# A change to a kernel

A Trainium2 kernel in Tile for eight cores. Each change is traced through the code before it is run; then its result is given, and at the end why.

## The inputs

From the reference program:

~~~python
kernel_name = 'mk_decoder_postln_d1_seqx_r4_0fdf3f'
~~~

The reference program's inputs, by name, type and shape, before any split over the cores:

~~~text
x: bfloat16 [8, 512, 256]
ctx_512: bfloat16 [8, 1024, 128]
L0_attn_W_qkv: bfloat16 [256, 3072]
L0_attn_RF: bfloat16 [16, 64, 64]
L0_attn_W_out: bfloat16 [1024, 256]
L0_attn_b_out: bfloat16 [256]
L0_xattn_Wk: bfloat16 [256, 256]
L0_xattn_bk: bfloat16 [256]
L0_xattn_Wq: bfloat16 [256, 256]
L0_xattn_bq: bfloat16 [256]
L0_xattn_Wv: bfloat16 [256, 256]
L0_xattn_bv: bfloat16 [256]
L0_xattn_Wck: bfloat16 [128, 256]
L0_xattn_bck: bfloat16 [256]
L0_xattn_Wcq: bfloat16 [256, 256]
L0_xattn_bcq: bfloat16 [256]
L0_xattn_Wcv: bfloat16 [128, 256]
L0_xattn_bcv: bfloat16 [256]
L0_xattn_Wp: bfloat16 [256, 256]
L0_xattn_bp: bfloat16 [256]
L0_ffn_gate_w: bfloat16 [8, 256]
L0_ffn_gate_b: bfloat16 [8]
L0_ffn_w1: bfloat16 [8, 1024, 256]
L0_ffn_b1: bfloat16 [8, 1024]
L0_ffn_w2: bfloat16 [8, 256, 1024]
L0_ffn_b2: bfloat16 [8, 256]
~~~

## The kernel

This version passes the check below.

~~~python
from concourse import mybir
import concourse.bass as bass
from concourse.masks import make_identity
BF = mybir.dt.bfloat16
F32 = mybir.dt.float32
U32 = mybir.dt.uint32
I32 = mybir.dt.int32
ET = mybir.EngineType
AF = mybir.ActivationFunctionType
OP = mybir.AluOpType
AX = mybir.AxisListType
PSUM = bass.MemoryType.PSUM
def input_shard_spec():
    C = ("core_a", "core_b", "hbm")
    return {"x": (C, None, None), "ctx_512": (C, None, None)}
def kernel(tc, ins, outs):
    nc = tc.nc
    I = {k.replace("L0_", ""): v for k, v in ins.items()}
    V, S, G, T, SY = nc.vector, nc.scalar, nc.gpsimd, nc.tensor, nc.sync
    CH = [(0, 256), (256, 256)]
    DENSE = 1024
    with (
        tc.tile_pool(name="c", bufs=1) as cp,
        tc.tile_pool(name="w2", bufs=2) as wk,
        tc.tile_pool(name="pp", bufs=8) as ppool,
        tc.tile_pool(name="xp", bufs=3) as xpool,
        tc.tile_pool(name="sh", bufs=1) as shp,
        tc.tile_pool(name="psA", bufs=3, space=PSUM) as psA,
        tc.tile_pool(name="psP", bufs=1, space=PSUM) as psP,
        tc.tile_pool(name="psB", bufs=1, space=PSUM) as psB,
    ):
        def ct(shape, dt=BF, name=None):
            return cp.tile(shape, dt, name=name)
        def big():
            return psA.tile([128, 1024], F32, name="big")
        roomy = [True]
        def ff(dt=F32):
            sh = [128, 512] if dt == F32 else [128, 1024]
            if roomy[0]:
                return psA.tile(sh, dt, name="wide", tag="big")
            return psB.tile(sh, dt, name="one", tag="sm")
        def ffb():
            return ff(BF)
        def sm():
            return psB.tile([128, 512], F32, name="sm")
        def smb():
            return psB.tile([128, 1024], BF, name="smb", tag="sm")
        warm = cp.tile([128, 512], BF, name="warm")
        V.memset(warm[:], 0.0)
        rfbd = cp.tile([128, 8, 128], BF, name="rfbd", tag="rf")
        V.memset(rfbd[:], 0.0)
        W = I["attn_W_qkv"]
        wkT = shp.tile([128, 8, 256], BF, name="wkT", tag="s0")
        wqT = shp.tile([128, 8, 256], BF, name="wqT", tag="s1")
        SY.dma_start_transpose(out=wkT[:], in_=W[:, 1024:2048])
        rf = I["attn_RF"].rearrange("(j t) d r -> t d j r", t=2)
        SY.dma_start(out=rfbd[0:64, :, 0:64], in_=rf[0])
        SY.dma_start(out=rfbd[64:128, :, 64:128], in_=rf[1])
        xT = ct([128, 2, 512], name="xT")
        SY.dma_start_transpose(out=xT[:], in_=I["x"][0])
        xtok = ct([128, 4, 256], name="xtok")
        SY.dma_start(out=xtok[:], in_=I["x"][0].rearrange("(t p) d -> p t d", p=128))
        SY.dma_start_transpose(out=wqT[:], in_=W[:, 0:1024])
        wva = shp.tile([128, 2, 1024], BF, name="wva", tag="s2")
        SY.dma_start(out=wva[:], in_=W.rearrange("(k p) n -> p k n", p=128)[:, :, 2048:3072])
        wout = shp.tile([128, 8, 256], BF, name="wout", tag="s3")
        SY.dma_start(out=wout[:], in_=I["attn_W_out"].rearrange("(j p) n -> p j n", p=128))
        ctxT = ct([128, 1024], name="ctxT")
        SY.dma_start_transpose(out=ctxT[:].rearrange("p (o n) -> p o n", o=1), in_=I["ctx_512"][0])
        def bcast_row(name, n=256):
            t = ct([128, n], name="bc_" + name)
            G.dma_start(out=t[:], in_=I[name][None, :].to_broadcast([128, n]))
            return t
        def wload(name, kk):
            t = ct([128, kk, 256], name="w_" + name)
            SY.dma_start(out=t[:], in_=I[name].rearrange("(k p) n -> p k n", p=128))
            return t
        wck_, wcv_ = wload("xattn_Wck", 1), wload("xattn_Wcv", 1)
        wq_, wcq_, wk_, wv_ = wload("xattn_Wq", 2), wload("xattn_Wcq", 2), wload("xattn_Wk", 2), wload("xattn_Wv", 2)
        wp_ = wload("xattn_Wp", 2)
        bout = bcast_row("attn_b_out")
        brow = cp.tile([1, 3, 16, 32], BF, name="brow", tag="brw")
        V.memset(brow[:], 0.0)
        for (nm, si, o) in (("bck", 2, 16), ("bq", 0, 0), ("bcq", 0, 16), ("bk", 1, 0)):
            G.dma_start(out=brow[0:1, si, :, o:o + 16], in_=I["xattn_" + nm].rearrange("(o h d) -> o h d", o=1, d=16))
        bcvB, bvB, bpB = bcast_row("xattn_bcv"), bcast_row("xattn_bv"), bcast_row("xattn_bp")
        hsel = ct([16, 8, 128], name="hsel")
        G.memset(hsel[:], 1.0)
        G.affine_select(out=hsel[:], in_=hsel[:], compare_op=OP.is_ge, fill=0.0, base=0,
                        pattern=[[128, 8], [1, 128]], channel_multiplier=-64)
        G.affine_select(out=hsel[:], in_=hsel[:], compare_op=OP.is_ge, fill=0.0, base=63,
                        pattern=[[-128, 8], [-1, 128]], channel_multiplier=64)
        ident = ct([128, 128], name="ident")
        make_identity(nc, ident[:])
        causal = ct([128, 2, 128], name="causal")
        V.memset(causal[:], 1.0)
        G.affine_select(out=causal[:], in_=causal[:], compare_op=OP.is_ge, fill=0.0, base=0,
                        pattern=[[0, 2], [1, 128]], channel_multiplier=-1)
        ones = ct([128, 16], name="ones")
        V.memset(ones[:], 1.0)
        cst = ct([128, 4], F32, name="cst")
        V.memset(cst[:, 0:1], -0.5)
        ltri = ct([128, 128], name="ltri")
        V.memset(ltri[:], 1.0)
        G.affine_select(out=ltri[:], in_=ltri[:], compare_op=OP.is_gt, fill=0.0, base=0,
                        pattern=[[1, 128]], channel_multiplier=-1)
        allone = ct([128, 128], name="allone")
        V.memset(allone[:], 1.0)
        iotaw = ct([128, 256], name="iotaw")
        G.iota(iotaw[:], pattern=[[1, 256]], base=0, channel_multiplier=0, allow_small_or_imprecise_dtypes=True)
        iota8 = ct([128, 8], F32, name="iota8")
        G.iota(iota8[:], pattern=[[1, 8]], base=0, channel_multiplier=0, allow_small_or_imprecise_dtypes=True)
        gbB = bcast_row("ffn_gate_b", 8)
        gw = ct([8, 256], name="gw")
        G.dma_start(out=gw[:], in_=I["ffn_gate_w"][:, :])
        b2r = ct([8, 256], name="b2r")
        G.dma_start(out=b2r[:], in_=I["ffn_b2"][:, :])
        w1T, w2T = [None] * 8, [None] * 8
        def expert_loads():
            late = {5: ("s2", "s6"), 6: ("s3", "s4")}
            for e in range(8):
                if e in late:
                    w1T[e] = shp.tile([128, 2, 1024], BF, name="w1T%d" % e, tag=late[e][0])
                    w2T[e] = shp.tile([128, 8, 256], BF, name="w2T%d" % e, tag=late[e][1])
                elif e == 7:
                    wt7 = shp.tile([128, 2, 8, 256], BF, name="wt7", tag="s5")
                    w1T[e] = wt7[:, 0].rearrange("p (k a) b -> p k (a b)", k=2)
                    w2T[e] = wt7[:, 1]
                else:
                    w1T[e] = ct([128, 2, 1024], name="w1T%d" % e)
                    w2T[e] = ct([128, 8, 256], name="w2T%d" % e)
                SY.dma_start_transpose(out=w1T[e][:] if e < 7 else w1T[e], in_=I["ffn_w1"][e])
                SY.dma_start_transpose(out=w2T[e][:] if e < 7 else w2T[e], in_=I["ffn_w2"][e])
        wfk = shp.tile([128, 2, 1024], BF, name="wfk", tag="s4")
        wfq = shp.tile([128, 2, 1024], BF, name="wfq", tag="s6")
        phik = shp.tile([128, 4, 1024], BF, name="phik", tag="s5")
        phiq = shp.tile([128, 8, 512], BF, name="phiq", tag="s7")
        xb = ct([128, 4, 256], F32, name="xb")
        ks = ct([128, 8, 2], name="ks")
        V.memset(ks[:], 0.0)
        kvbd = cp.tile([128, 8, 128], BF, name="kvbd", tag="kvbd")
        V.memset(kvbd[:], 0.0)
        def burn(ps, cols):
            while cols > 0:
                n = min(cols, 512)
                T.matmul(ps[:, 0:n], warm[:, 0:128], warm[:, 0:n], start=True, stop=True)
                cols -= n
        def burn_pv(cols):
            burn(psP.tile([128, 512], F32, name="bn", tag="pv"), cols)
        def phik_tile(t, act):
            ps = big()
            for hf in range(2):
                for kk in range(2):
                    T.matmul(ps[:, hf * 512:hf * 512 + 512], xT[:, kk, t * 128:t * 128 + 128],
                             wfk[:, kk, hf * 512:hf * 512 + 512], start=kk == 0, stop=kk == 1)
            evac(act, phik[:, t], ps[:], True)
        def evac(act, dst, src, relu=False):
            if act:
                S.activation(dst, src, AF.Relu if relu else AF.Copy)
            elif relu:
                V.tensor_scalar(dst, src, 0.0, None, OP.max)
            else:
                V.tensor_copy(dst, src)
        def fuse(dst, wT, kk, act):
            ps = big()
            for j in range(8):
                T.matmul(ps[:, j * 128:j * 128 + 128], wT[:, j, kk * 128:kk * 128 + 128], rfbd[:, j, :], start=True, stop=True)
            evac(act, dst[:, kk], ps[:])
        def phiq_unit(jj, act):
            ps = big()
            for u in range(2):
                for kk in range(2):
                    T.matmul(ps[:, u * 512:u * 512 + 512], wfq[:, kk, (2 * jj + u) * 128:(2 * jj + u) * 128 + 128],
                             xT[:, kk, :], start=kk == 0, stop=kk == 1)
            evac(act, phiq[:, 2 * jj:2 * jj + 2], ps[:].rearrange("p (j n) -> p j n", j=2), True)
        def kct_unit(g, hf, ps, act):
            T.matmul(ps[:], wckp[:].rearrange("p h z -> p (h z)")[:, g * 128:g * 128 + 128],
                     ctxT[:, hf * 512:hf * 512 + 512], start=True, stop=True)
            if act:
                S.activation(KCT[:, g, hf * 512:hf * 512 + 512], ps[:], AF.Identity, bias=bcol[:, 2, g:g + 1])
            else:
                V.tensor_scalar(KCT[:, g, hf * 512:hf * 512 + 512], ps[:], bcol[:, 2, g:g + 1], None, OP.add)
        def vc_unit(k2, ps):
            for u in range(2):
                T.matmul(ps[:, u * 256:u * 256 + 256], ctxT[:, (k2 * 2 + u) * 128:(k2 * 2 + u) * 128 + 128], wcv_[:, 0, :], start=True, stop=True)
            S.copy(VC[:, k2 * 2:k2 * 2 + 2, :, 0:16], ps[:].rearrange("p (u h d) -> p u h d", u=2, d=16))
        def pvb():
            return psP.tile([128, 512], F32, name="pvx", tag="pv")
        def norm_mm():
            ps = ff()
            for t in range(4):
                for j in range(8):
                    T.matmul(ps[:, t * 16 + 2 * j:t * 16 + 2 * j + 2], phiq[:, j, t * 128:t * 128 + 128], ks[:, j, :],
                             start=True, stop=True)
            nrm = ct([128, 64], F32, name="nrm")
            V.tensor_scalar(nrm[:], ps[:, 0:64], 1e-6, None, OP.add)
            recb = ct([128, 64], name="recb")
            with nc.allow_low_precision("normaliser reciprocal rounded to bf16 as a matmul operand"):
                V.reciprocal(recb[:], nrm[:])
            return recb
        def x1_tile(t):
            ps = ff()
            for j in range(8):
                T.matmul(ps[:, 0:256], phiq[:, j, t * 128:t * 128 + 128], gm[0][:, j, :], start=j == 0, stop=j == 7)
            r = wk.tile([128, 256], F32, name="r1")
            V.tensor_tensor(r[:], ps[:, 0:256], xb[:, t], OP.add)
            mu, rs = stats(r[:], "a")
            x1b = wk.tile([128, 256], BF, name="x1b")
            V.tensor_scalar(x1b[:], r[:], mu, rs, OP.subtract, OP.mult)
            x1f = wk.tile([128, 256], F32, name="x1f")
            G.tensor_scalar(x1f[:], r[:], mu, rs, OP.subtract, OP.mult)
            G.tensor_tensor(x1p[:, t], x1f[:], bpB2[:], OP.add)
            return x1b
        def x1_turn(t, x1b, act):
            pt = ffb()
            for kk in range(2):
                T.transpose(pt[:, kk * 128:kk * 128 + 128], x1b[:, kk * 128:kk * 128 + 128], ident[:])
            evac(act, x1T[:, :, t * 128:t * 128 + 128], pt[:, 0:256].rearrange("p (k n) -> p k n", k=2))
        def qk_unit(lo, n, dst, wt, si, gg, alt):
            m = 512 // n
            ps = ff()
            for u in range(m):
                g = gg + u
                for kk in range(2):
                    T.matmul(ps[:, u * n:u * n + n], wt[:, kk].rearrange("p h z -> p (h z)")[:, g * 128:g * 128 + 128],
                             x1T[:, kk, lo:lo + n], start=kk == 0, stop=kk == 1)
            if alt:
                for u in range(m):
                    g = gg + u
                    S.activation(dst[:, g, lo:lo + n], ps[:, u * n:u * n + n], AF.Identity, bias=bcol[:, si, g:g + 1])
            else:
                V.tensor_tensor(dst[:, gg:gg + m, lo:lo + n], ps[:, 0:m * n].rearrange("p (g n) -> p g n", g=m),
                                bcol[:, si, gg:gg + m].unsqueeze(2).to_broadcast([128, m, n]), OP.add)
        def va_unit(lo, n, act):
            nt, t0 = n // 128, lo // 128
            ps = ff()
            for t in range(nt):
                for kk in range(2):
                    T.matmul(ps[:, t * 256:t * 256 + 256], x1T[:, kk, lo + t * 128:lo + t * 128 + 128], wv_[:, kk, :], start=kk == 0, stop=kk == 1)
            evac(act, VA[:, t0:t0 + nt, :, 0:16], ps[:, 0:256 * nt].rearrange("p (t h d) -> p t h d", t=nt, d=16))
        def value_bias():
            bs = ct([128, 256], name="bs")
            G.tensor_tensor(bs[:], bvB[:], bcvB[:], OP.add)
            pt = smb()
            for kk in range(2):
                T.transpose(pt[:, kk * 128:kk * 128 + 128], bs[:, kk * 128:kk * 128 + 128], ident[:])
            bt = ct([128, 2, 128], name="bt")
            V.tensor_copy(bt[:], pt[:, 0:256].rearrange("p (k n) -> p k n", k=2))
            ps = sm()
            for kk in range(2):
                T.matmul(ps[:, 0:256], bt[:, kk], wp_[:, kk, :], start=kk == 0, stop=kk == 1)
            V.tensor_tensor(bpB2[:], ps[:, 0:256], bpB[:], OP.add)
        def start_phase():
            for kk in range(2):
                fuse(wfk, wkT, kk, kk == 0)
            for t in range(4):
                G.tensor_tensor(xb[:, t], xtok[:, t], bout[:], OP.add)
            burn_pv(1024)
            for t in range(4):
                phik_tile(t, t % 2 == 0)
            fuse(wfq, wqT, 0, True)
            fuse(wfq, wqT, 1, False)
            bias_cols()
            kct_unit(0, 0, pvb(), True)
            at = shp.tile([128, 2, 1024], BF, name="at", tag="s0")
            for kk in range(2):
                ps = big()
                for hf in range(2):
                    for t in range(4):
                        T.matmul(ps[:, hf * 512:hf * 512 + 512], xtok[:, t, kk * 128:kk * 128 + 128],
                                 phik[:, t, hf * 512:hf * 512 + 512], start=t == 0, stop=t == 3)
                evac(kk == 0, at[:, kk], ps[:])
                phiq_unit(kk, kk == 1)
            ps = sm()
            for j in range(8):
                for t in range(4):
                    T.matmul(ps[:, j:j + 1], phik[:, t, j * 128:j * 128 + 128], ones[:, 0:1], start=t == 0, stop=t == 3)
            V.tensor_copy(ks[0:64, :, 0], ps[0:64, 0:8])
            V.tensor_copy(ks[64:128, :, 1], ps[64:128, 0:8])
            phiq_unit(2, False)
            for jj in range(2):
                ps = big()
                for u in range(4):
                    j = jj * 4 + u
                    for kk in range(2):
                        T.matmul(ps[:, u * 128:u * 128 + 128], wva[:, kk, j * 128:j * 128 + 128], at[:, kk, j * 128:j * 128 + 128],
                                 start=kk == 0, stop=kk == 1)
                pv3 = ps[:, 0:512].rearrange("p (j r) -> p j r", j=4)
                for q in range(2):
                    evac(jj == 0, kvbd[64 * q:64 * q + 64, jj * 4:jj * 4 + 4, 64 * q:64 * q + 64],
                         pv3[64 * q:64 * q + 64, :, 64 * q:64 * q + 64])
            phiq_unit(3, True)
            kct_unit(0, 1, pvb(), True)
            recb = norm_mm()
            Gm = shp.tile([128, 8, 256], BF, name="Gm", tag="s2")
            gm.append(Gm)
            for jj in range(2):
                ps = big()
                for u in range(4):
                    j = jj * 4 + u
                    T.matmul(ps[:, u * 256:u * 256 + 256], kvbd[:, j, :], wout[:, j, :], start=True, stop=True)
                evac(True, Gm[:, jj * 4:jj * 4 + 4], ps[:].rearrange("p (j n) -> p j n", j=4))
            pt = ffb()
            for t in range(4):
                T.transpose(pt[0:16, t * 128:t * 128 + 128], recb[:, t * 16:t * 16 + 16], ident[:])
            recT = ct([16, 512], name="recT")
            V.tensor_copy(recT[:], pt[0:16, 0:512])
            vc_unit(0, pvb())
            value_bias()
            for jj in range(4):
                ps = big()
                for u in range(2):
                    T.matmul(ps[:, u * 512:u * 512 + 512], hsel[:, 2 * jj + u, :], recT[:], start=True, stop=True)
                V.tensor_tensor(phiq[:, 2 * jj:2 * jj + 2], phiq[:, 2 * jj:2 * jj + 2], ps[:].rearrange("p (j n) -> p j n", j=2), OP.mult)
                if jj < 3:
                    vc_unit(jj + 1, pvb())
            x1s = [x1_tile(0), x1_tile(1)]
            burn_pv(512)
            x1_turn(0, x1s[0], False)
            x1s.append(x1_tile(2))
            x1_turn(1, x1s[1], True)
            x1s.append(x1_tile(3))
            lo, n = CH[0]
            k = 0
            for (dst, wt, si) in ((QT, wqq, 0), (KT, wkp, 1)):
                for gg in (0, 2):
                    qk_unit(lo, n, dst, wt, si, gg, k % 2 == 0)
                    k += 1
            va_unit(lo, n, True)
            x1_turn(2, x1s[2], True)
            x1_turn(3, x1s[3], True)
        gm = []
        bpB2 = ct([128, 256], F32, name="bpB2")
        wqq = ct([128, 2, 16, 32], name="wqq")
        wkp = ct([128, 2, 16, 32], name="wkp")
        wckp = ct([128, 16, 32], name="wckp")
        V.memset(wkp[:], 0.0)
        V.memset(wckp[:], 0.0)
        def hv(t):
            return t[:].rearrange("p k (h d) -> p (k h) d", d=16)
        G.tensor_copy(wckp[:, :, 16:32], hv(wck_))
        G.tensor_copy(wqq[:].rearrange("p k h z -> p (k h) z")[:, :, 0:16], hv(wq_))
        G.tensor_copy(wqq[:].rearrange("p k h z -> p (k h) z")[:, :, 16:32], hv(wcq_))
        G.tensor_copy(wkp[:].rearrange("p k h z -> p (k h) z")[:, :, 0:16], hv(wk_))
        x1p = ct([128, 4, 256], F32, name="x1p")
        x1T = ct([128, 2, 512], name="x1T")
        QT = shp.tile([128, 4, 512], BF, name="QT", tag="s0")
        KT = shp.tile([128, 4, 512], BF, name="KT", tag="s1")
        KCT = shp.tile([128, 4, 1024], BF, name="KCT", tag="kct")
        VC = ct([128, 8, 16, 32], name="VC")
        VA = ct([128, 4, 16, 32], name="VA")
        V.memset(VC[:], 0.0)
        V.memset(VA[:], 0.0)
        V.memset(VC[:, :, :, 16:17], 1.0)
        V.memset(VA[:, :, :, 16:17], 1.0)
        x2 = xb
        acc = xb
        x2h = cp.tile([128, 4, 256], BF, name="x2h", tag="rf")
        hTs = [ct([128, 8, 256], name="hT%d" % i) for i in range(2)]
        for h in hTs:
            G.memset(h[:], 0.0)
        xsT = ct([128, 2, 512], name="xsT")
        G.memset(xsT[:], 0.0)
        ysT = ct([128, 2, 512], name="ysT")
        ybs = [ct([128, 2, 256], name="yb%d" % i) for i in range(2)]
        for h in ybs:
            G.memset(h[:], 0.0)
        osb = cp.tile([128, 4, 256], BF, name="osb", tag="kvbd")
        gwT = ct([128, 2, 8], name="gwT")
        b1T = ct([128, 8, 8], F32, name="b1T")
        bcol = ct([128, 3, 4], F32, name="bcol")
        def bias_cols():
            ps = sm()
            for si in range(3):
                for g in range(4):
                    T.matmul(ps[:, si * 4 + g:si * 4 + g + 1], brow[0:1, si].rearrange("o h z -> o (h z)")[:, g * 128:g * 128 + 128],
                             ones[0:1, 0:1], start=True, stop=True)
            V.tensor_copy(bcol[:], ps[:, 0:12].rearrange("p (s g) -> p s g", s=3))
        def gate_cols():
            b1r = cp.tile([8, 1024], BF, name="b1r", tag="brw")
            G.dma_start(out=b1r[:], in_=I["ffn_b1"][:, :])
            ps = smb()
            for kk in range(2):
                T.transpose(ps[:, kk * 8:kk * 8 + 8], gw[:, kk * 128:kk * 128 + 128], ident[0:8, 0:8])
            for hb in range(8):
                T.transpose(ps[:, 16 + hb * 8:16 + hb * 8 + 8], b1r[:, hb * 128:hb * 128 + 128], ident[0:8, 0:8])
            V.tensor_copy(gwT[:], ps[:, 0:16].rearrange("p (k e) -> p k e", k=2))
            V.tensor_copy(b1T[:], ps[:, 16:80].rearrange("p (k e) -> p k e", k=8))
        def drain(g):
            for _ in g:
                pass
        def stats(r, sx):
            st = wk.tile([128, 6], F32, name="st" + sx)
            V.bn_stats(st[:], r)
            mv = wk.tile([128, 2], F32, name="mv" + sx)
            V.bn_aggr(mv[:], st[:])
            rs = wk.tile([128, 2], F32, name="rs" + sx)
            G.tensor_scalar(rs[:, 0:1], mv[:, 1:2], 1e-5, None, OP.add)
            G.tensor_tensor(rs[:, 1:2], rs[:, 0:1], cst[:, 0:1], OP.pow)
            return mv[:, 0:1], rs[:, 1:2]
        def attn2_chunk(lo, n, Qs, Ks, Qc, Kc, fill, ysb, steps):
            d0, nt = lo // 128, n // 128
            def pack(items):
                us, cur, tot = [], [], 0
                for (kt, q0, w) in items:
                    if tot + w > 512:
                        us.append((cur, tot))
                        cur, tot = [], 0
                    cur.append((kt, q0, w, tot))
                    tot += w
                us.append((cur, tot))
                return us
            cross = [(kt, 0, n) for kt in range(8)]
            self_ = [(kt, 0, n) for kt in range(d0)] + [(d0 + i, i * 128, n - i * 128) for i in range(nt)]
            todo = []
            for g in range(4):
                for u in pack(cross):
                    todo.append((g, 0, u))
                for u in pack(self_):
                    todo.append((g, 1, u))
            pvt = {}
            late = []
            def scores(i):
                g, kind, (items, tot) = todo[i]
                Q, K = (Qs, Ks) if kind else (Qc, Kc)
                scs = [psA.tile([128, 2, 512], F32, name="sc", tag="big") for _ in range(2)]
                for (kt, q0, w, off) in items:
                    for hh in range(4):
                        T.matmul(scs[hh // 2][:, hh % 2, off:off + w], K[32 * hh:32 * hh + 32, g, kt * 128:kt * 128 + 128],
                                 Q[32 * hh:32 * hh + 32, g, lo + q0:lo + q0 + w], start=True, stop=True)
                P = []
                for pr in range(2):
                    p = ppool.tile([128, 2, 512], BF, name="P")
                    S.activation(p[:, :, 0:tot], scs[pr][:, :, 0:tot], AF.Exp, scale=0.25)
                    if kind:
                        for (kt, q0, w, off) in items:
                            if kt >= d0:
                                G.tensor_tensor(p[:, :, off:off + 128], p[:, :, off:off + 128], causal[:], OP.mult)
                    P.append(p)
                return P
            def group_end(g, po):
                pt = smb()
                for qt in range(nt):
                    for s in range(2):
                        c0 = (qt * 2 + s) * 128
                        T.transpose(pt[:, c0:c0 + 128], po[:, s, qt * 128:qt * 128 + 128], ident[:])
                p5 = pt[:, 0:256 * nt].rearrange("p (t s h z) -> p t s h z", t=nt, s=2, h=4)
                rc = wk.tile([128, 2, 2, 4, 1], F32, name="rc")
                V.reciprocal(rc[:, 0:nt], p5[:, :, :, :, 16:17])
                yt = wk.tile([128, 2, 2, 4, 16], F32, name="yt")
                for s in range(2):
                    V.tensor_tensor(yt[:, 0:nt, s], p5[:, :, s, :, 0:16], rc[:, 0:nt, s].to_broadcast([128, nt, 4, 16]), OP.mult)
                V.tensor_tensor(ysb[:, 0:nt, g * 64:g * 64 + 64].rearrange("p t (h d) -> p t h d", h=4),
                                yt[:, 0:nt, 0], yt[:, 0:nt, 1], OP.add)
            def pvs_(i, P):
                g, kind, (items, tot) = todo[i]
                if g not in pvt:
                    pvt[g] = psP.tile([128, 512], F32, name="pv")
                pv = pvt[g]
                vt = VA if kind else VC
                b = 256 * kind
                for (kt, q0, w, off) in items:
                    first, last = (kt == 0), (kt == (d0 + nt - 1 if kind else 7))
                    for hh in range(4):
                        T.matmul(pv[32 * hh:32 * hh + 32, b + q0:b + q0 + w], vt[:, kt, g * 4 + hh, :],
                                 P[hh // 2][:, hh % 2, off:off + w], start=first, stop=last, skip_group_check=True)
                if i + 1 == len(todo) or todo[i + 1][0] != g:
                    po = wk.tile([128, 2, 256], BF, name="pvo")
                    V.tensor_copy(po[:, :, 0:n], pv[:].rearrange("p (s m) -> p s m", s=2)[:, :, 0:n])
                    late.append((g, po))
            Ps = {}
            for i in range(len(todo) + 2):
                if i < len(todo):
                    Ps[i] = scores(i)
                next(fill, 0)
                if late:
                    group_end(*late.pop())
                if i >= 2:
                    pvs_(i - 2, Ps.pop(i - 2))
                if steps > 1:
                    next(fill, 0)
            group_end(*late.pop())
        def post_attn2(lo, n, ysb, route, tail):
            d0, nt = lo // 128, n // 128
            al = ff
            pt = al(BF)
            for qt in range(nt):
                for kk in range(2):
                    c0 = (qt * 2 + kk) * 128
                    T.transpose(pt[:, c0:c0 + 128], ysb[:, qt, kk * 128:kk * 128 + 128], ident[:])
            yT = wk.tile([128, 4, 128], BF, name="yT")
            V.tensor_copy(yT[:, 0:2 * nt], pt[:, 0:256 * nt].rearrange("p (k n) -> p k n", k=2 * nt))
            yield 1
            ps = al(F32)
            for qt in range(nt):
                for kk in range(2):
                    T.matmul(ps[:, qt * 256:qt * 256 + 256], yT[:, qt * 2 + kk], wp_[:, kk, :], start=kk == 0, stop=kk == 1)
            xlos = []
            for qt in range(nt):
                t = d0 + qt
                r = wk.tile([128, 256], F32, name="r2")
                V.tensor_tensor(r[:], ps[:, qt * 256:qt * 256 + 256], x1p[:, t], OP.add)
                mu, rs = stats(r[:], "b")
                V.tensor_scalar(x2[:, t], r[:], mu, rs, OP.subtract, OP.mult)
                if tail:
                    S.copy(x2h[:, t], x2[:, t])
                else:
                    V.tensor_copy(x2h[:, t], x2[:, t])
                xlo = wk.tile([128, 256], BF, name="xlo")
                V.tensor_tensor(xlo[:], x2[:, t], x2h[:, t], OP.subtract)
                xlos.append(xlo)
            yield 1
            yield 1
            yield 1
            pt = al(BF)
            for qt in range(nt):
                for z in range(2):
                    src = xlos[qt][:] if z else x2h[:, d0 + qt]
                    for kk in range(2):
                        c0 = (qt * 4 + z * 2 + kk) * 128
                        T.transpose(pt[:, c0:c0 + 128], src[:, kk * 128:kk * 128 + 128], ident[:])
            xhl = wk.tile([128, 8, 128], BF, name="xhl")
            if tail:
                S.copy(xhl[:, 0:4], pt[:, 0:512].rearrange("p (k n) -> p k n", k=4))
                V.tensor_copy(xhl[:, 4:4 * nt], pt[:, 512:512 * nt].rearrange("p (k n) -> p k n", k=4 * nt - 4))
            else:
                V.tensor_copy(xhl[:, 0:4 * nt], pt[:, 0:512 * nt].rearrange("p (k n) -> p k n", k=4 * nt))
            yield 1
            ps = al(F32)
            for qt in range(nt):
                for z in range(4):
                    T.matmul(ps[:, qt * 8:qt * 8 + 8], xhl[:, qt * 4 + z], gwT[:, z % 2, :], start=z == 0, stop=z == 3)
            lg = wk.tile([128, 2, 8], F32, name="lg")
            V.tensor_tensor(lg[:, 0:nt], ps[:, 0:8 * nt].rearrange("p (t e) -> p t e", t=nt), gbB[:].unsqueeze(1).to_broadcast([128, nt, 8]), OP.add)
            for qt in range(nt):
                m8 = wk.tile([128, 8], F32, name="m8")
                i8 = wk.tile([128, 8], U32, name="i8")
                V.max_with_indices(m8[:], i8[:], lg[:, qt])
                idf = wk.tile([128, 1], F32, name="idf")
                V.tensor_copy(idf[:], i8[:, 0:1])
                V.tensor_scalar(route["ol"][:, qt, 0:8], iota8[:], idf[:], None, OP.is_equal)
                V.tensor_scalar(route["ol"][:, qt, 8:16], iota8[:], idf[:], None, OP.is_gt)
            yield 1
            yield 1
            yield from route_chunk(lo, n, route, al)
            pt = al(BF)
            for qt in range(nt):
                T.transpose(pt[0:8, qt * 128:qt * 128 + 128], route["ol"][:, qt, 0:8], ident[:])
            ohT = wk.tile([8, 256], BF, name="ohT")
            V.tensor_copy(ohT[:, 0:n], pt[0:8, 0:n])
            yield 1
            ps = al(F32)
            for qt in range(nt):
                T.matmul(ps[:, qt * 256:qt * 256 + 256], ohT[:, qt * 128:qt * 128 + 128], b2r[:], start=True, stop=True)
            V.tensor_tensor(acc[:, d0:d0 + nt], ps[:, 0:256 * nt].rearrange("p (t d) -> p t d", t=nt), x2[:, d0:d0 + nt], OP.add)
            yield 1
        def new_route(i):
            return {"i": i, "ol": ct([128, 2, 16], name="ol%d" % i), "perm": ct([128, 2, 256], name="perm%d" % i),
                    "permT": ct([128, 2, 256], name="permT%d" % i)}
        def route_chunk(lo, n, R, al):
            nt = n // 128
            ol = R["ol"]
            ps = al(F32)
            for t in range(nt):
                mm = [(ltri, ol[:, t, 0:8])] + [(allone, ol[:, u, 0:8]) for u in range(t)] + [(allone, ol[:, u, 8:16]) for u in range(nt)]
                for i, (a, b) in enumerate(mm):
                    T.matmul(ps[:, t * 8:t * 8 + 8], a[:], b, start=i == 0, stop=i == len(mm) - 1)
            for t in range(nt):
                T.matmul(ps[0:1, 64:80], ones[:, 0:1], ol[:, t, :], start=t == 0, stop=t == nt - 1)
            ci = ct([1, 16], I32, name="ci%d" % R["i"])
            V.tensor_scalar(ci[:, 0:8], ps[0:1, 64:72], 1.0, None, OP.max)
            V.tensor_copy(ci[:, 8:16], ps[0:1, 72:80])
            pm = wk.tile([128, 2, 8], F32, name="pm")
            V.tensor_tensor(pm[:, 0:nt], ps[:, 0:8 * nt].rearrange("p (t e) -> p t e", t=nt), ol[:, 0:nt, 0:8], OP.mult)
            pg = wk.tile([128, 2], F32, name="pg")
            V.tensor_reduce(pg[:, 0:nt], pm[:, 0:nt], AX.X, OP.add)
            for t in range(nt):
                V.tensor_scalar(R["perm"][:, t, 0:n], iotaw[:, 0:n], pg[:, t:t + 1], None, OP.is_equal)
            yield 1
            yield 1
            b0 = R["i"] * 8
            R["ci"] = ci
            pt = al(BF)
            for t in range(nt):
                for b in range(nt):
                    T.transpose(pt[:, b * 256 + t * 128:b * 256 + t * 128 + 128], R["perm"][:, t, b * 128:b * 128 + 128], ident[:])
            for b in range(nt):
                V.tensor_copy(R["permT"][:, b, 0:n], pt[:, b * 256:b * 256 + n])
            yield 1
        def ffn_counts(n, R, engs):
            b0 = R["i"] * 8
            _, cnt = nc.values_load_multi_w_load_instructions(R["ci"][0:1, 0:8], engines=[e for (_, e) in engs], min_val=1, max_val=n,
                                                              skip_runtime_bounds_check_because="a count of at most n one-hot rows, floored at 1")
            for (eng, et) in engs:
                R[et] = []
                for e in range(8):
                    sr = eng.shape_register(b0 + e)
                    eng.move_shape([sr], [[(1, cnt[e])]])
                    R[et].append(sr)
        def ffn_regs(n, R):
            _, base = nc.values_load_multi_w_load_instructions(R["ci"][0:1, 9:16], engines=[ET.Pool], min_val=0, max_val=n,
                                                               skip_runtime_bounds_check_because="a prefix sum of counts of n one-hot rows")
            R["base"] = [0] + list(base)
            ffn_counts(n, R, [(T, ET.PE), (V, ET.DVE)])
        def ffn_chunk(lo, n, R, tail):
            t0, nt = lo // 128, n // 128
            ps = ff()
            for kk in range(2):
                for t in range(nt):
                    T.matmul(ps[:, kk * 256:kk * 256 + n], x2h[:, t0 + t, kk * 128:kk * 128 + 128], R["perm"][:, t, 0:n],
                             start=t == 0, stop=t == nt - 1)
            V.tensor_copy(xsT[:, :, 0:n], ps[:].rearrange("p (k n) -> p k n", k=2)[:, :, 0:n])
            yield 1
            def hstep(e, half, xs):
                pe, dv = R[ET.PE][e], R[ET.DVE][e]
                hT = hTs[e % 2]
                for hp in range(4 * half, 4 * half + 4, 2):
                    ps = ff()
                    for u in range(2):
                        for kk in range(2):
                            T.matmul(ps[:, u * 256:u * 256 + n].shape_from_register(pe), w1T[e][:, kk, (hp + u) * 128:(hp + u) * 128 + 128],
                                     xs[:, kk, 0:n].shape_from_register(pe), start=kk == 0, stop=kk == 1)
                    for u in range(2):
                        hb = hp + u
                        if roomy[0] and (hp // 2) % 2:
                            ac = R[ET.Activation][e]
                            S.activation(hT[:, hb, 0:n].shape_from_register(ac), ps[:, u * 256:u * 256 + n].shape_from_register(ac),
                                         AF.Relu, bias=b1T[:, hb, e:e + 1])
                        else:
                            V.tensor_scalar(hT[:, hb, 0:n].shape_from_register(dv), ps[:, u * 256:u * 256 + n].shape_from_register(dv),
                                            b1T[:, hb, e:e + 1], 0.0, OP.add, OP.max)
                    yield 1
            def ystep(e):
                pe, dv = R[ET.PE][e], R[ET.DVE][e]
                hT = hTs[e % 2]
                yb = ybs[e % 2]
                ps = ff()
                for kk in range(2):
                    for hb in range(8):
                        T.matmul(ps[:, kk * 256:kk * 256 + n].shape_from_register(pe), w2T[e][:, hb, kk * 128:kk * 128 + 128],
                                 hT[:, hb, 0:n].shape_from_register(pe), start=hb == 0, stop=hb == 7)
                for kk in range(2):
                    if roomy[0] and kk:
                        ac = R[ET.Activation][e]
                        S.activation(yb[:, kk, 0:n].shape_from_register(ac), ps[:, kk * 256:kk * 256 + n].shape_from_register(ac), AF.Copy)
                    else:
                        V.tensor_scalar(yb[:, kk, 0:n].shape_from_register(dv), ps[:, kk * 256:kk * 256 + n].shape_from_register(dv), 1.0, None, OP.mult)
                G.tensor_copy(ysT[:, :, bass.ds(R["base"][e], n)] if e else ysT[:, :, 0:n], yb[:, :, 0:n])
            def take(e):
                xs = xpool.tile([128, 2, 256], BF, name="xs")
                G.tensor_copy(xs[:, :, 0:n], xsT[:, :, bass.ds(R["base"][e], n)] if e else xsT[:, :, 0:n])
                return xs
            xq = [take(0), take(1)]
            for e in range(9):
                if e < 8:
                    xs = xq.pop(0)
                    yield from hstep(e, 0, xs)
                if e:
                    ystep(e - 1)
                    yield 1
                if e < 8:
                    yield from hstep(e, 1, xs)
                    if e + 2 < 8:
                        xq.append(take(e + 2))
            pt = ffb()
            for b in range(nt):
                for kk in range(2):
                    T.transpose(pt[:, b * 256 + kk * 128:b * 256 + kk * 128 + 128], ysT[:, kk, b * 128:b * 128 + 128], ident[:])
            ys = wk.tile([128, 2, 256], BF, name="ys")
            V.tensor_copy(ys[:, 0:nt], pt[:, 0:256 * nt].rearrange("p (b d) -> p b d", b=nt))
            for t in range(nt):
                ps = ff()
                for b in range(nt):
                    T.matmul(ps[:, 0:256], R["permT"][:, b, t * 128:t * 128 + 128], ys[:, b], start=b == 0, stop=b == nt - 1)
                V.tensor_tensor(acc[:, t0 + t], ps[:, 0:256], acc[:, t0 + t], OP.add)
                mu, rs = stats(acc[:, t0 + t], "c")
                V.tensor_scalar(osb[:, t0 + t], acc[:, t0 + t], mu, rs, OP.subtract, OP.mult)
                yield 1
        R = [new_route(0), new_route(1)]
        ysbs = [wk.tile([128, 2, 256], BF, name="ysb") for _ in range(2)]
        with tc.manual_schedule(engines={ET.PE}):
            burn(big(), 512 * 14)
            start_phase()
            expert_loads()
            gate_cols()
            lo, n = CH[1]
            def qk_step(*a):
                def f():
                    qk_unit(*a)
                    yield 1024
                return f
            def va_step():
                va_unit(lo, n, False)
                yield 512
            qk = [qk_step(lo, n, dst, wt, si, gg, False) for (dst, wt, si) in ((QT, wqq, 0), (KT, wkp, 1)) for gg in (0, 2)] + [va_step]
            def fill1():
                for g in range(1, 4):
                    kct_unit(g, 0, ff(), False)
                    yield 1024
                    kct_unit(g, 1, ff(), False)
                    yield 1024
                    for _ in range(g - 1):
                        yield from qk.pop(0)()
                for f in qk:
                    yield from f()
            f1 = fill1()
            roomy[0] = False
            attn2_chunk(*CH[0], QT, KT, QT, KCT, f1, ysbs[0], 1)
            drain(f1)
            def fill2():
                yield from post_attn2(*CH[0], ysbs[0], R[0], False)
                ffn_regs(CH[0][1], R[0])
                yield 1
                yield from ffn_chunk(*CH[0], R[0], False)
            f2 = fill2()
            attn2_chunk(*CH[1], QT, KT, QT, KCT, f2, ysbs[1], 1)
            roomy[0] = True
            ffn_counts(CH[0][1], R[0], [(S, ET.Activation)])
            for _ in post_attn2(*CH[1], ysbs[1], R[1], True):
                for _ in range(3):
                    next(f2, 0)
            ffn_regs(CH[1][1], R[1])
            ffn_counts(CH[1][1], R[1], [(S, ET.Activation)])
            drain(f2)
        ev0 = shp.tile([128, 8, 512], BF, name="ev0", tag="s7")
        ev1 = shp.tile([128, 8, 512], BF, name="ev1", tag="kct")
        with tc.collective(replica_groups=[list(range(8))], shared_outs=[ev0[:], ev1[:]], sems=2) as cc:
            (ra, rb) = cc.sems
            cc.remote_dma_broadcast_einops(ev0[:], osb[:, 0:2].rearrange("p t d -> p (t d)"), remote_sem=ra, repeat="R p f -> S p R f")
            drain(ffn_chunk(*CH[1], R[1], True))
            cc.remote_dma_broadcast_einops(ev1[:], osb[:, 2:4].rearrange("p t d -> p (t d)"), remote_sem=rb, repeat="R p f -> S p R f")
            cc.wait_inc(ra, 16, acquire=[ev0[:]])
            cc.wait_inc(rb, 16, acquire=[ev1[:]])
        for c, ev in enumerate((ev0, ev1)):
            for b in range(8):
                (SY if b % 2 else S).dma_start(out=outs[0][b, 256 * c:256 * c + 256].rearrange("(t p) d -> p t d", p=128),
                                               in_=ev[:, b].rearrange("p (t d) -> p t d", t=2))
~~~

## The check

Each version is built for the chip and then run in the instruction-level simulator with its race detector on. The run must end, and the outputs must be finite and agree with the reference within bounds. A version can fail by a data race, a semaphore race, a deadlock, NaN or inf, wrong values, a read of memory that it has not written, or a refusal by the build. The simulator fills memory that was never written with NaN and refuses most reads of bytes that still belong to an earlier tile. Tile gives a tile its slot at its first write; tiles of one tag take their slots in the order in which the code first writes them, while other ready work may be reordered; a deadlock over slots is found when the kernel is built.

## Change 1, to the kernel above

~~~diff
--- before.py
+++ after.py
@@ -18,6 +18,7 @@
     I = {k.replace("L0_", ""): v for k, v in ins.items()}
     V, S, G, T, SY = nc.vector, nc.scalar, nc.gpsimd, nc.tensor, nc.sync
     CH = [(0, 256), (256, 256)]
+    LIM = 57600.0
     DENSE = 1024
     with (
         tc.tile_pool(name="c", bufs=1) as cp,
@@ -33,6 +34,8 @@
             return cp.tile(shape, dt, name=name)
         def big():
             return psA.tile([128, 1024], F32, name="big")
+        def big_b():
+            return psA.tile([128, 1024], BF, name="bigb", tag="big")
         roomy = [True]
         def ff(dt=F32):
             sh = [128, 512] if dt == F32 else [128, 1024]
@@ -488,7 +491,7 @@
                 for kk in range(2):
                     c0 = (qt * 2 + kk) * 128
                     T.transpose(pt[:, c0:c0 + 128], ysb[:, qt, kk * 128:kk * 128 + 128], ident[:])
-            yT = wk.tile([128, 4, 128], BF, name="yT")
+            yT = wk.tile([128, 4, 128], BF, name="yT", bufs=1)
             V.tensor_copy(yT[:, 0:2 * nt], pt[:, 0:256 * nt].rearrange("p (k n) -> p k n", k=2 * nt))
             yield 1
             ps = al(F32)
@@ -519,7 +522,7 @@
                     for kk in range(2):
                         c0 = (qt * 4 + z * 2 + kk) * 128
                         T.transpose(pt[:, c0:c0 + 128], src[:, kk * 128:kk * 128 + 128], ident[:])
-            xhl = wk.tile([128, 8, 128], BF, name="xhl")
+            xhl = wk.tile([128, 8, 128], BF, name="xhl", bufs=1)
             if tail:
                 S.copy(xhl[:, 0:4], pt[:, 0:512].rearrange("p (k n) -> p k n", k=4))
                 V.tensor_copy(xhl[:, 4:4 * nt], pt[:, 512:512 * nt].rearrange("p (k n) -> p k n", k=4 * nt - 4))
@@ -677,6 +680,87 @@
                 V.tensor_scalar(osb[:, t0 + t], acc[:, t0 + t], mu, rs, OP.subtract, OP.mult)
                 yield 1
         R = [new_route(0), new_route(1)]
+        bones = ct([128, 32], name="bones")
+        G.memset(bones[:], 1.0)
+        G.affine_select(out=bones[:], in_=bones[:], compare_op=OP.is_ge, fill=0.0, base=0,
+                        pattern=[[-16, 32]], channel_multiplier=1)
+        G.affine_select(out=bones[:], in_=bones[:], compare_op=OP.is_ge, fill=0.0, base=15,
+                        pattern=[[16, 32]], channel_multiplier=-1)
+        flag = ct([1, 1], I32, name="flag")
+        def bound_steps():
+            mx = ct([128, 4], F32, name="mx")
+            for i, (src, c0) in enumerate(((QT, 0), (KT, 0), (KCT, 0), (KCT, 512))):
+                sq = shp.tile([128, 4, 512], BF, name="sq", tag="s7")
+                V.tensor_tensor(sq[:], src[:, :, c0:c0 + 512], src[:, :, c0:c0 + 512], OP.mult)
+                yield 1
+                yield 1
+                ps = ff()
+                for g in range(4):
+                    T.matmul(ps[32 * g:32 * g + 32, :], bones[:], sq[:, g], start=True, stop=True)
+                V.tensor_reduce(mx[:, i:i + 1], ps[:], AX.X, OP.max)
+                yield 1
+            k2 = ct([128, 2], F32, name="k2")
+            V.tensor_reduce(k2[:, 0:1], mx[:, 1:4], AX.X, OP.max)
+            V.tensor_tensor(k2[:, 1:2], k2[:, 0:1], mx[:, 0:1], OP.mult)
+            okb = ct([128, 1], name="okb")
+            V.tensor_scalar(okb[:], k2[:, 1:2], LIM, None, OP.is_le)
+            yield 1
+            ps = ff()
+            T.matmul(ps[0:1, 0:1], okb[:], allone[:, 0:1], start=True, stop=True)
+            V.tensor_scalar(flag[:], ps[0:1, 0:1], -1.0, 128.0, OP.mult, OP.add)
+            yield 1
+        def true_max():
+            neg = ct([128, 128], F32, name="neg")
+            G.memset(neg[:], 0.0)
+            G.affine_select(out=neg[:], in_=neg[:], compare_op=OP.is_ge, fill=-3.0e38, base=0,
+                            pattern=[[-1, 128]], channel_multiplier=1)
+            mcol = ct([128, 4, 32], F32, name="mcol")
+            for t in range(4):
+                for h in range(16):
+                    g, p0 = h // 4, (h % 4) * 32
+                    q = QT[p0:p0 + 32, g, t * 128:t * 128 + 128]
+                    ps = big()
+                    for hf in range(2):
+                        T.matmul(ps[:, hf * 512:hf * 512 + 512], q, KCT[p0:p0 + 32, g, hf * 512:hf * 512 + 512], start=True, stop=True)
+                    V.tensor_reduce(mcol[:, t, 16 + h:17 + h], ps[:], AX.X, OP.max)
+                    ps = big()
+                    T.matmul(ps[:, 0:t * 128 + 128], q, KT[p0:p0 + 32, g, 0:t * 128 + 128], start=True, stop=True)
+                    V.tensor_tensor(ps[:, t * 128:t * 128 + 128], ps[:, t * 128:t * 128 + 128], neg[:], OP.add)
+                    V.tensor_reduce(mcol[:, t, h:h + 1], ps[:, 0:t * 128 + 128], AX.X, OP.max)
+            mneg = ct([128, 4, 32], name="mneg")
+            V.tensor_scalar(mneg[:], mcol[:], -1.0, None, OP.mult)
+            pt = big_b()
+            for t in range(4):
+                T.transpose(pt[0:32, t * 128:t * 128 + 128], mneg[:, t], ident[:])
+            mT = ct([32, 512], name="mT")
+            V.tensor_copy(mT[:], pt[0:32, 0:512])
+            sel = cp.tile([32, 2, 4, 4, 32], BF, name="sel", tag="brw")
+            G.memset(sel[:], 0.0)
+            rows = ct([1, 4, 4, 32], name="rows")
+            G.memset(rows[:], 0.0)
+            G.memset(rows[:, 0, :, 0:16], 1.0)
+            G.memset(rows[:, 1, :, 16:32], 1.0)
+            G.memset(rows[:, 2, :, 16:17], 1.0)
+            G.memset(rows[:, 3, :, 0:1], 1.0)
+            for kind in range(2):
+                z = 0 if kind else 16
+                v = sel[:, kind, :, :, z:z + 1]
+                G.affine_select(out=v, in_=v, compare_op=OP.not_equal, fill=1.0, base=-16 * kind,
+                                pattern=[[-4, 4], [-1, 4], [0, 1]], channel_multiplier=1)
+            ps = big()
+            for i in range(4):
+                T.matmul(ps[:, i:i + 1], rows[:, i].rearrange("o h z -> o (h z)"), ones[0:1, 0:1], start=True, stop=True)
+            cols = ct([128, 4], F32, name="cols")
+            V.tensor_copy(cols[:], ps[:, 0:4])
+            QC = shp.tile([128, 4, 512], BF, name="QC", tag="s7")
+            for kind, dst in ((1, QC), (0, QT)):
+                for g in range(4):
+                    ps = big()
+                    T.matmul(ps[:, 0:512], sel[:, kind, g].rearrange("c h z -> c (h z)"), mT[:], start=True, stop=True)
+                    V.scalar_tensor_tensor(dst[:, g], QT[:, g], cols[:, kind:kind + 1], ps[:, 0:512], OP.mult, OP.add)
+            V.tensor_scalar(KT[:], KT[:], cols[:, 2:3], None, OP.add)
+            V.tensor_scalar(KCT[:], KCT[:], cols[:, 3:4], None, OP.add)
+            return QC
         ysbs = [wk.tile([128, 2, 256], BF, name="ysb") for _ in range(2)]
         with tc.manual_schedule(engines={ET.PE}):
             burn(big(), 512 * 14)
@@ -708,14 +792,26 @@
             attn2_chunk(*CH[0], QT, KT, QT, KCT, f1, ysbs[0], 1)
             drain(f1)
             def fill2():
+                yield from bound_steps()
                 yield from post_attn2(*CH[0], ysbs[0], R[0], False)
-                ffn_regs(CH[0][1], R[0])
-                yield 1
-                yield from ffn_chunk(*CH[0], R[0], False)
             f2 = fill2()
             attn2_chunk(*CH[1], QT, KT, QT, KCT, f2, ysbs[1], 1)
+            drain(f2)
+            unsafe = nc.values_load(flag[0:1, 0:1], min_val=0, max_val=128,
+                                    skip_runtime_bounds_check_because="128 minus a count of at most 128 ones")
+            with tc.If(unsafe != 0, preferred_fallthrough_block=False):
+                roomy[0] = True
+                QC = true_max()
+                roomy[0] = False
+                none = iter(())
+                for c in range(2):
+                    attn2_chunk(*CH[c], QT, KT, QC, KCT, none, ysbs[c], 1)
+                roomy[0] = True
+                drain(post_attn2(*CH[0], ysbs[0], R[0], True))
             roomy[0] = True
+            ffn_regs(CH[0][1], R[0])
             ffn_counts(CH[0][1], R[0], [(S, ET.Activation)])
+            f2 = ffn_chunk(*CH[0], R[0], False)
             for _ in post_attn2(*CH[1], ysbs[1], R[1], True):
                 for _ in range(3):
                     next(f2, 0)
~~~

### Trace

1. The hunks, in order.
   - `LIM = 57600.0` is a constant.
   - `big_b` is a BF16 PSUM tile of 2 KiB, tag "big" (psA, 3 slots of 4 KiB).
   - `yT` and `xhl` go to `bufs=1`.
   - `bones`, `flag`, `bound_steps` add small tiles, `sq` on tag s7, and `ff()` PSUM tiles.
   - `true_max` adds `neg`, `mcol`, `mneg`, `mT`, `rows`, `cols`, `sel` (tag brw) and `QC` (tag s7).
   - `fill2` now runs `bound_steps` and `post_attn2`. `ffn_regs` and `ffn_chunk` move after a new `tc.If(unsafe != 0, ...)`, whose body reruns attention and `post_attn2(*CH[0], ysbs[0], R[0], True)`.

2. Space, in bytes per partition.
   - The `c` pool: weights, constants and small tiles up to `b2r` are 25,472; five expert pairs 40,960; everything from `xb` to the two routes and `ci0`, `ci1` 52,224. That is 118,656.
   - `sh`: six tags of 4,096 and three of 8,192 (s5, s7, kct), 49,152.
   - `w2`: 12,384 doubled, 24,768. `pp` 16,384, `xp` 3,072.
   - Before: 212,032. New tiles add 64+4×32+512+512+256+1024+1024+32 = 3,552; the single-buffered `yT` and `xhl` return 1,024+2,048 = 3,072. After: 212,512.
   - About 208 KiB is usable, about 212,800. It fits with about 300 bytes left. `sel` is 2,048 in the 3,072 slot of brw. PSUM keeps 6+1+1 banks.

3. Does `sq` collide with `phiq` on s7? The last reader of `phiq` is the matmul in `x1_tile(3)`, in `start_phase`, long before. Trip 0 writes `sq` from QT, two yields later four matmuls read it, and `tensor_reduce` fills `mx[:, 0:1]`. Trip 1's write waits for those matmuls, already issued on PE. Trip 3 reads KCT columns 512..1023. `drain(f1)` precedes, so QT, KT and KCT are complete. No slot cycle.

4. Are the bound's operands legal? `ps[32 * g:32 * g + 32, :]` starts at 0, 32, 64, 96 with 512 fp32 columns, one bank. The four matmuls each set `start=True`; the Trainium skill's PSUM page says the clearing covers the bank on the quadrants written, so the four do not disturb one another. All 128 rows are written: columns 8..31 of `bones` are zero, giving zero rows rather than unwritten ones.

5. The threshold: rows hold the squared norms of 16-wide blocks. A product of at most 57,600 bounds |q·k| by 240, times 0.25 is 60, and exp(60) is finite. `okb` is 1 per partition, the sum is 128, and `flag` = 0. For ordinary inputs `unsafe` is 0 and the body is skipped; the passing kernel handles these inputs with no max at all, which fits a skip, though the input values are not printed.

6. Is the taken branch sound? For t=3, h=15: g=3, p0=96, operands on partitions 96..127, K=32. The masking add has one PSUM input and one SBUF input. `mcol` columns 0..15 are self and 16..31 cross. `sel` kind 1 places rows 16..31 at z=0, and `QC` keeps dims 16..31 while `KCT` gains one at z=0; kind 0 mirrors it in `QT`. `QC` is formed before `QT` is overwritten. `sc`, `P`, `pv` and `pvo` live and die inside the body. The selection of rows and columns closes.

7. Moved reads: which tiles written inside the body are read after it?
   - `ysbs`, `x2`, `x2h`, `acc`, `R["ol"]`, `perm`, `permT` are objects created once, outside. If the body is skipped, their earlier contents stand under the same tile.
   - `route_chunk`, however, runs `ci = ct([1, 16], I32, name="ci%d" % R["i"])` on each call, then `R["ci"] = ci`. For R[0] this now happens twice while the kernel is traced: once in `fill2`, once in the body.

8. Following `ci0`. Python traces the body whatever `unsafe` will be. After it, `R[0]["ci"]` is the second tile. Its tag is "ci0" in `c` with one slot, so it takes the first tile's bytes at its first write, `V.tensor_scalar(ci[:, 0:8], ps[0:1, 64:72], 1.0, None, OP.max)`. That write, and the one to `ci[:, 8:16]`, exist only inside the If.
   Then `ffn_regs(CH[0][1], R[0])` reads `R["ci"][0:1, 9:16]` and `R["ci"][0:1, 0:8]`, outside the If, through the second tile. There is no Else that writes it.

9. Does any line close this on a skipped body? The first `ci0`, written in `fill2`, has no reader left, since `ffn_regs` moved past the rebinding. At run time the 64 bytes hold the correct counts, but they were written as the first tile; the second has taken nothing. The check refuses most reads of bytes that still belong to an earlier tile. If the simulator keeps ownership at run time, this load is refused. If it only looks at values, the old counts are right. No printed line restores the earlier name.

10. Remaining places. `ffn_counts` for ACT follows `ffn_regs`, so `R[ET.Activation]` and `R[ET.PE]` are set before `ffn_chunk` starts with `roomy[0] = True`. `f2` is redefined and drained at the end. Single-buffered `yT` and `xhl` are each read by the next PE step before a later write; PE order shows no cycle. `rows`, `mT` and `neg` are written whole before use.

11. Weighing: the space is tight but fits, and the bound arithmetic holds. The one open fault is the load from the second `ci0` after a skipped body, met at the first `values_load_multi` of `ffn_regs`. It should fail as a read of bytes of an earlier tile; the residual doubt is how ownership is recorded across the If, and whether the builder objects earlier.

Verdict before the run: it reads memory that it has not written, or goes out of bounds (chance of passing: 36 in 100).

### Result

The version read memory that it had not written, or went out of bounds.

~~~text
concourse.bass_interp.WorkerFailure: Worker process crashed during simulation: 1 (exit code 1), 2 (exit code 1), 3 (exit code 1), 4 (exit code 1), 5 (exit code 1), 6 (exit code 1), 7 (exit code 1), 8 (exit code 1)
Worker 1 raised RuntimeError: Attempt to read data for sbuf tensor ci0_3848 (id: 406) accessed memory that's potentially conflicting with
- ci0_1956 (line 34, id: 256)
~~~

## Trying a fix

Steps 8 and 9 found this fault. The message's `ci0_3848` is the second `ci0`, written only in the skipped body; `ci0_1956`, from `fill2`, still owns the bytes. One `ci` made in `new_route` supplies the same tile to both traced calls and covers `ci1` too.

~~~diff
--- before.py
+++ after.py
@@ -560,5 +560,5 @@
         def new_route(i):
             return {"i": i, "ol": ct([128, 2, 16], name="ol%d" % i), "perm": ct([128, 2, 256], name="perm%d" % i),
-                    "permT": ct([128, 2, 256], name="permT%d" % i)}
+                    "permT": ct([128, 2, 256], name="permT%d" % i), "ci": ct([1, 16], I32, name="ci%d" % i)}
         def route_chunk(lo, n, R, al):
             nt = n // 128
@@ -571,5 +571,5 @@
             for t in range(nt):
                 T.matmul(ps[0:1, 64:80], ones[:, 0:1], ol[:, t, :], start=t == 0, stop=t == nt - 1)
-            ci = ct([1, 16], I32, name="ci%d" % R["i"])
+            ci = R["ci"]
             V.tensor_scalar(ci[:, 0:8], ps[0:1, 64:72], 1.0, None, OP.max)
             V.tensor_copy(ci[:, 8:16], ps[0:1, 72:80])
@@ -583,5 +583,4 @@
             yield 1
             b0 = R["i"] * 8
-            R["ci"] = ci
             pt = al(BF)
             for t in range(nt):
~~~

`fill2` writes the single tile unconditionally, and the body only rewrites it, so `ffn_regs` reads owned, correct counts on either path. Each route keeps one 64-byte slot, leaving the space total unchanged. The other route results are already objects made once outside the body. The remaining risk is a second fault hidden behind this load: the moved `ffn_chunk`, or the tiles of shared tags around the skipped body. Their consumers appear to follow fresh writes outside it. Chance of passing: 85 in 100.

The patched version passed the check.

The run confirms that `ffn_regs` now reads a tile written on the skipped path, and that no further fault shows there. It does not exercise the body of the If, and the patched version was not run on a chip. The patch cures the fault: one tile per route carries the counts across the branch. It gives up no overlap and no part of the change. `ci1` had no fault to mend; its hunk is shared.

## Why change 1 failed

The rule is the check's: most reads of bytes that still belong to an earlier tile are refused, this load among them, and a tile takes its slot at its first write. Python traces the If body whatever the flag is, so a name rebound there stays rebound after the join.

In the passing kernel each route calls `route_chunk` once, with no branch between write and read.

On a chip the skipped path would find the first call's correct counts in the same slot; by the code only the checker objects. Not run.

The trace in hindsight. The verdict before the run was right, and so was the forecast for the patched version. Steps 7 to 9 decided it: the rebinding, the writes found only in the If body, the read after it. The result settles step 9's doubt, since ownership does hold at run time when the body is skipped.

Step 2's space count holds on a recount: before the change, one copy of the `wk` tiles sums to 12,164 bytes unpadded and to 12,384 with each tile rounded up to 32 bytes, and the 212,032 and 212,512 follow from it. Step 9's "the 64 bytes" is right for 16 int32. Step 5's skipped body was a forecast over unprinted inputs; the message bears it out, since a taken body would have written the second `ci0` before the read. Step 6's account of the taken branch is therefore untested by either run.

To carry over. When code inside a runtime If creates a tile, directly or through a helper, check whether a read after the join goes through that tile; if it does and only the body writes the tile, a skipped body leaves it unwritten.
